# A change to a kernel

A Trainium2 kernel in raw Bass. Each change is traced through the code before it is run; then its result is given, and at the end why.

## The inputs

From the reference program:

~~~python
kernel_name = 'mk_adj_preln_d4_adj_r2_19f644'
~~~

The reference program's inputs, by name, type and shape:

~~~text
x: float32 [8, 1024, 128]
adj: int32 [8, 1024, 1024]
L0_gnn_W: float32 [256, 128]
L0_gnn_b: float32 [128]
L1_gnn_W: float32 [128, 128]
L1_gnn_a: float32 [256, 1]
L2_gnn_W: float32 [128, 128]
L2_gnn_a: float32 [32]
L2_gnn_bias: float32 [128]
L3_gnn_a_0: float32 [128, 1]
L3_gnn_a_1: float32 [128, 1]
L3_gnn_a_2: float32 [128, 1]
L3_gnn_a_3: float32 [128, 1]
~~~

## The kernel

This version passes the check below. Parts that the changes do not touch are left out, as marked.

~~~python
from contextlib import ExitStack
import concourse.bass as bass
from concourse import mybir
ALU = mybir.AluOpType
ACT = mybir.ActivationFunctionType
AX = mybir.AxisListType
F32 = mybir.dt.float32
BF16 = mybir.dt.bfloat16
I32 = mybir.dt.int32
U16 = mybir.dt.uint16
P = 128
EPS = 1e-5
FIRST = 25
HEADS = 8
KINDS = 4
NEG = -float(2 ** 66)
LOWEST = -3.0e38
SLOPE1, SLOPE2, SLOPE3 = 0.4, 0.2, 0.2
PAD = 16
def graph_layers(nc, x, adj, W0, b0, W1, a1, W2, a2, bias2, a3, out):
    B, N, D = x.shape
    T = N // P
    HALF = N // 2
    HID = D // HEADS
    STRIDE = N + PAD
    ROUNDS = -(-FIRST // 8)
    PARTS = (range(0, (FIRST + 1) // 2), range((FIRST + 1) // 2, FIRST))
    LOADS = 7 + HEADS + KINDS
    QUAD = 4
    ROWS = T + HEADS * T
    GROUPS = ROWS // QUAD
    SLOTS = 2 * HEADS
    A_H0, A_H1, A_PARTS1, A_MASK1, A_H2, A_PARTS2 = 0, 1, 2, 3, 3 + T // 2, 4 + T // 2
    A_S2, A_MASK2 = A_PARTS2 + 1, A_PARTS2 + 2
    A_BACK = A_MASK2 + HEADS * T // 2
    A_H3, A_L3 = A_BACK + 1, A_BACK + 2
    A_USES = A_L3 + 2 * T
    B_AGG, B_ADJ, B_U1, B_MASK1 = 0, 1, 1 + T // 2, 2 + T // 2
    B_U2 = B_MASK1 + T // 2
    B_MASK2 = B_U2 + HEADS // 2
    B_BACK = B_MASK2 + HEADS * T // 2
    B_L3 = B_BACK + 1
    B_USES = B_L3 + 2 * T
    C_ADJ, C_S1, C_U2, C_L2, C_L3 = 0, T // 2, T // 2 + 1, T // 2 + 1 + HEADS // 2, T // 2 + 2 + HEADS // 2
    C_USES = C_L3 + T
    O_L0, O_V1, O_L1, O_V2, O_L2, O_L3 = range(6)
    O_USES = O_L3 + T
    hrows = nc.dram_tensor("hrows", [B * STRIDE, D], F32, kind="Internal").ap()
    x_view = x.rearrange("b (t p) f -> b p t f", p=P)
    out_view = out.rearrange("b (t p) f -> b p t f", p=P)
    def flat(ap):
        return ap.rearrange("p a f -> p (a f)")
    with ExitStack() as ctx:
        def sb(name, shape, dt):
            return ctx.enter_context(nc.sbuf_tensor(name, shape, dt))
        def psum(name, shape, dt):
            return ctx.enter_context(nc.psum_tensor(name, shape, dt))
        def sem(name):
            return ctx.enter_context(nc.semaphore(name))
        identity = sb("identity", [P, P], F32)
        identity16 = sb("identity16", [P, P], BF16)
        ones = sb("ones", [P, P], F32)
        ones16 = sb("ones16", [P, 1], BF16)
# ... lines 64 to 78 left out
        xg = sb("xg", [P, T, D], F32)
        h = sb("h", [P, T, D], F32)
        hT = sb("hT", [D, N], F32)
        s = sb("s", [P, T, D], F32)
        adj_nat = sb("adj_nat", [P, 2, T, N], BF16)
        adj_turned = sb("adj_turned", [P, T, N], BF16)
        agg = sb("agg", [P, T, D], F32)
        U = sb("U", [P, HEADS, N], F32)
        W = sb("W", [P, SLOTS, N], F32)
        V = sb("V", [P, T, HEADS], F32)
# ... lines 89 to 95 left out
        key = sb("key", [P, N], F32)
        top = sb("top", [P, 8 * ROUNDS], F32)
        index = sb("index", [P, 2, FIRST], I32)
        near = sb("near", [P, FIRST, D], F32)
        near_max = sb("near_max", [P, D], F32)
# ... lines 101 to 117 left out
        squares = sb("squares", [P, 1], F32)
        beyond = sb("beyond", [P, 1], F32)
# ... lines 120 to 122 left out
        aggT = W[:, 7, :]
# ... lines 124 to 126 left out
        psA = psum("psA", [P, N], F32)
        psB = psum("psB", [P, N], F32)
        psC = psum("psC", [P, N], F32)
        acc = psum("acc", [P, N], F32)
        consts_loaded = sem("consts_loaded")
        all_x_loaded = sem("all_x_loaded")
        rows_stored = sem("rows_stored")
        graph_loaded = sem("graph_loaded")
        adj_in_loaded = [sem(f"adj_in_loaded{q}") for q in range(2)]
        out_stored = sem("out_stored")
        gathered = [sem(f"gathered{c}") for c in range(2)]
# ... lines 138 to 149 left out
        hT_ready = sem("hT_ready")
        adj_nat_ready = sem("adj_nat_ready")
        adj_turned_ready = sem("adj_turned_ready")
        adj_keyed = sem("adj_keyed")
        near_used = [sem(f"near_used{c}") for c in range(2)]
        index_ready = sem("index_ready")
        agg_ready = sem("agg_ready")
        aggT_ready = sem("aggT_ready")
        A_full, A_free = sem("A_full"), sem("A_free")
        B_full, B_free = sem("B_full"), sem("B_free")
        C_full, C_free = sem("C_full"), sem("C_free")
        O_full, O_free = sem("O_full"), sem("O_free")
# ... lines 162 to 176 left out
        beyond_ready = sem("beyond_ready")
# ... lines 178 to 182 left out
        passed = sem("passed")
        block = ctx.enter_context(nc.Block())
        @block.sync
        def _(sp):
# ... lines 187 to 195 left out
            loads += [(a3_cols[:, k:k + 1], a3[k]) for k in range(KINDS)]
            sp.wait_ge(cleared, 2)
            for b in range(B):
                sp.dma_start(W[:, b, :].rearrange("p (t f) -> p t f", t=T), x_view[b]).then_inc(all_x_loaded, 16)
            for dst, src in loads:
                sp.dma_start(dst, src).then_inc(consts_loaded, 16)
            def load_adj_tile(b, t):
                if not isinstance(b, int) or b * T + t >= 2:
                    sp.wait_ge(adj_keyed, b * T + (t - 1))
                    sp.wait_ge(adj_nat_ready, b * T + (t - 1))
                sp.dma_start(adj_in[:, t % 2, :], adj[b, t * P:(t + 1) * P, :]).then_inc(adj_in_loaded[t % 2], 16)
            load_adj_tile(0, 0)
            load_adj_tile(0, 1)
            sp.wait_ge(first_h, B)
            for b in range(B):
                sp.dma_start(hrows[b * STRIDE:b * STRIDE + N, :].rearrange("(t p) f -> p t f", p=P),
                             U[:, b, :].rearrange("p (t f) -> p t f", t=T)).then_inc(rows_stored, 16)
            sp.wait_ge(zeroed, 3)
            for b in range(B):
                sp.dma_start(hrows[b * STRIDE + N:(b + 1) * STRIDE, :], zeros[:]).then_inc(rows_stored, 16)
            for t in range(2, T):
                load_adj_tile(0, t)
            sp.wait_ge(rows_stored, 2 * B * 16)
            def graph(b, prep):
                sp.dma_start(xg[:], x_view[b]).then_inc(graph_loaded, 16)
                sp.dma_start(h[:], hrows[bass.ds(b * STRIDE, N), :].rearrange("(t p) f -> p t f", p=P))\
                    .then_inc(graph_loaded, 16)
                if prep:
                    for t in range(T):
                        load_adj_tile(b + 1, t)
                sp.wait_ge(x_updated, b * 4 + 4)
                sp.dma_start(out_view[b], xg[:]).then_inc(out_stored, 16)
                sp.wait_ge(out_stored, b * 16 + 16)
                sp.sem_inc(passed, 1)
            with sp.Fori(0, B - 1) as b:
                graph(b, True)
            graph(B - 1, False)
        @block.gpsimd
        def _(pool):
            nc.gpsimd.memset(identity[:], 0.0).then_inc(zeroed, 1)
            nc.gpsimd.memset(identity16[:], 0.0).then_inc(zeroed, 1)
            nc.gpsimd.memset(zeros[:], 0.0).then_inc(zeroed, 1)
            nc.gpsimd.memset(ones[:], 1.0).then_inc(consts_made, 1)
            nc.gpsimd.memset(ones16[:], 1.0).then_inc(consts_made, 1)
            pool.wait_ge(zeroed, 3)
            for m in (identity, identity16):
# ... lines 242 to 247 left out
            for part in range(3):
                pool.wait_ge(consts_made, 4 + part)
                rows = pick[32 * part:32 * part + HEADS, :, :]
                nc.gpsimd.affine_select(out=rows, in_=rows, compare_op=ALU.not_equal, fill=1.0, base=0,
# ... lines 252 to 273 left out
        def _(dve):
            def norm_stats(xv, ready, made, count, scaled):
# ... lines 276 to 285 left out
                nc.vector.scalar_tensor_tensor(out=minus_mean[:], in0=mean_var[:, :, 0], scalar=-1.0,
                                               in1=rstd[:], op0=ALU.mult, op1=ALU.mult).then_inc(scaled, 1)
            for b in range(B):
                dve.wait_ge(all_x_loaded, B * 16)
# ... lines 290 to 305 left out
                dve.drain()
            dve.drain()
            nc.vector.memset(peak[:], 0.0).then_inc(weights_made, 1)
            def neighbour_list(b, t, q):
                dve.wait_ge(adj_in_loaded[q], b * (16 * T // 2) + (t - q) * 8 + 16)
                dve.sem_inc(passed, 1)
                nc.vector.scalar_tensor_tensor(out=key[:], in0=adj_in[:, q, :], scalar=0.0, in1=countdown[:],
                                               op0=ALU.not_equal, op1=ALU.mult).then_inc(adj_keyed, 1)
                dve.drain()
                for r in range(ROUNDS):
                    nc.vector.max(out=top[:, 8 * r:8 * r + 8], in_=key[:])
                    dve.drain()
                    if r < ROUNDS - 1:
                        nc.vector.match_replace(out=key[:], in_to_replace=top[:, 8 * r:8 * r + 8],
                                                in_values=key[:], imm_value=0.0)
                        dve.drain()
                nc.vector.tensor_scalar(index[:, q, :], top[:, 0:FIRST], -1.0, row_base[:, bass.ds(b, 1)],
                                        ALU.mult, ALU.add).then_inc(index_ready, 1)
            def neighbour_max(b, t):
                row = agg[:, bass.ds(t, 1), :].rearrange("p a f -> p (a f)")
                dve.drain()
                for c, part in enumerate(PARTS):
                    size = len(part) * 16
                    dve.wait_ge(gathered[c], b * (T * size) + t * size + size)
                    nc.vector.reduce_max(row if c == 0 else near_max[:],
                                         near[:, part.start:part.stop, :].rearrange("p k f -> p f k"),
                                         AX.X).then_inc(near_used[c], 1)
                dve.drain()
                nc.vector.tensor_tensor(row, row, near_max[:], ALU.max).then_inc(agg_ready, 1)
            neighbour_list(0, 0, 0)
            for t in range(1, T):
                neighbour_list(0, t, t % 2)
                neighbour_max(0, t - 1)
            def normalise(b, layer):
                norm_stats(xg[:], var_ready, std_ready, b * 3 + layer, scale_ready)
            def split_left(b, layer, slope, heads, o_use):
                dve.wait_ge(O_full, b * O_USES + o_use + 1)
                u = acc[:, 0:T * heads].rearrange("p (t h) -> p t h", h=heads)
                v = acc[:, T * heads:2 * T * heads].rearrange("p (t h) -> p t h", h=heads)
                nc.vector.tensor_scalar(V[:, :, 0:heads], v, 1.0 - slope, None, ALU.mult).then_inc(v_ready, 1)
                nc.vector.tensor_scalar(su[:, :, 0:heads], u, slope, None, ALU.mult)
                if layer == 1:
                    nc.vector.tensor_tensor(near_max[:], acc[:, HALF:HALF + P], identity[:], ALU.mult)
                    dve.drain()
                    nc.vector.reduce_sum(squares[:], near_max[:], AX.X)
                    dve.drain()
                    nc.vector.tensor_tensor(beyond[:], squares[:], acc[:, HALF + P:HALF + P + 1],
                                            ALU.not_equal).then_inc(beyond_ready, 1)
                else:
                    nc.vector.tensor_copy(many_kinds[:], acc[0:1, HALF:HALF + 1]).then_inc(many_kinds_ready, 1)
                dve.drain()
                dve.sem_inc(O_free, 1)
                src = su
                for part in range(3):
                    dst = parts[:, :, 32 * part:32 * part + heads]
                    last = nc.vector.tensor_copy(dst, src[:, :, 0:heads])
                    if part < 2:
                        dve.drain()
                        nc.vector.tensor_tensor(rest[:, :, 0:heads], src[:, :, 0:heads], dst, ALU.subtract)
                        dve.drain()
                        src = rest
                last.then_inc(parts_ready, 1)
            def score_row(b, n, slot, a_first, b_first):
                full, free, ps, count = ((A_full, A_free, psA, b * A_USES + a_first),
                                         (B_full, B_free, psB, b * B_USES + b_first))[slot % 2]
                dve.wait_ge(row_relu, b * ROWS + n)
                dve.wait_ge(full, count)
                dve.sem_inc(passed, 1)
                col = slot % 8
                nc.vector.tensor_tensor_reduce(out=W[:, slot, :], in0=W[:, slot, :], in1=ps[:], scale=1.0,
                                               scalar=LOWEST, op0=ALU.add, op1=ALU.max,
                                               accum_out=peak[:, col:col + 1]).then_inc(free, 1)
            def shifts(lo):
                nc.vector.tensor_scalar(minus_max[:, lo:lo + 4], peak[:, lo:lo + 4], -1.0, None,
                                        ALU.mult).then_inc(shift_ready, 1)
            def update_x(src, b, layer):
                nc.vector.tensor_tensor(flat(xg[:]), src, flat(xg[:]), ALU.add).then_inc(x_updated, 1)
            def graph(b, prep):
                neighbour_max(b, T - 1)
                dve.wait_ge(graph_loaded, b * 32 + 32)
                dve.wait_ge(O_full, b * O_USES + O_L0 + 1)
                nc.vector.scalar_tensor_tensor(out=flat(xg[:]), in0=acc[:], scalar=0.0, in1=flat(xg[:]),
                                               op0=ALU.max, op1=ALU.add).then_inc(x_updated, 1)
                dve.wait_ge(x_updated, b * 4 + 1)
                dve.sem_inc(O_free, 1)
# ... lines 391 to 397 left out
                for g in range(2):
                    for jt in range(4 * g, 4 * g + 4):
# ... lines 400 to 403 left out
                        nc.vector.tensor_scalar(mask_rows[:, jt % 2, :], adj_turned[:, jt, :], 0.0, NEG,
                                                ALU.is_le, ALU.mult).then_inc(masks_ready, 1)
                        if jt >= 4 * g + 1:
                            score_row(b, jt, jt - 1, A_MASK1 + (jt - 1) // 2 + 1, B_MASK1 + (jt - 1) // 2 + 1)
# ... lines 408 to 411 left out
                for jt in range(T):
                    nc.vector.tensor_scalar(adj_turned[:, jt, :], adj_turned[:, jt, :], 0.0, NEG,
                                            ALU.is_equal, ALU.mult).then_inc(masks_ready, 1)
                dve.wait_ge(s_ready, b * 2 + 1)
                for g in range(2):
# ... lines 417 to 427 left out
                update_x(gelu_out, b, 1)
                dve.wait_ge(x_updated, b * 4 + 2)
                normalise(b, 2)
                split_left(b, 2, SLOPE2, HEADS, O_V2)
                if prep:
                    neighbour_max(b + 1, 1)
                    neighbour_list(b + 1, 3, 1)
                dve.wait_ge(s_ready, b * 2 + 2)
                def scale_s(jt, lo):
                    dve.wait_ge(row_probs, b * ROWS + jt * HEADS + (T + lo + QUAD))
                    nc.vector.reciprocal(inv_total[:, lo:lo + 4], total[:, lo:lo + 4])
                    dve.drain()
                    cols = slice(lo * HID, (lo + 4) * HID)
                    nc.vector.tensor_tensor(
                        s_now[:, cols].rearrange("p (h e) -> p h e", h=4),
                        s[:, bass.ds(jt, 1), cols].rearrange("p a (h e) -> p (a h) e", h=4),
                        inv_total[:, lo:lo + 4].unsqueeze(2).to_broadcast([P, 4, HID]), ALU.mult).then_inc(s_scaled, 1)
                def score_tiles(quad, more):
                    before = None
                    for c in range(4):
                        jt = quad * 4 + c
                        for lo in (0, 4):
                            for hd in range(lo, lo + QUAD):
                                if hd == lo + 2 and before:
                                    scale_s(*before)
                                    before = None
                                score_row(b, jt * HEADS + (T + hd + 1), (c % 2) * HEADS + hd,
                                          jt * (HEADS // 2) + (A_MASK2 + hd // 2 + 1),
                                          jt * (HEADS // 2) + (B_MASK2 + hd // 2 + 1))
                            before = (jt, lo)
                            dve.drain()
                            shifts(lo)
                        if c % 2 == 0:
                            more(quad * 2 + c // 2, c // 2)
                    scale_s(*before)
                def next_lists(n, q):
                    if prep:
                        neighbour_max(b + 1, n + 2)
                        neighbour_list(b + 1, n + 4, q)
                dve.sem_inc(passed, 1)
                with dve.Fori(0, T // 4) as quad:
                    score_tiles(quad, next_lists)
                for q, (ps, full, count, free) in enumerate(((psA, A_full, b * A_USES + A_BACK + 1, A_free),
                                                             (psB, B_full, b * B_USES + B_BACK + 1, B_free))):
                    dve.wait_ge(full, count)
# ... lines 473 to 481 left out
                if prep:
                    neighbour_max(b + 1, T - 2)
                dve.wait_ge(hT_ready, b * 4 + 4)
                def scale_left(it, q):
                    dve.wait_ge(B_full, b * B_USES + it * 2 + (B_L3 - 2))
                    for k in range(KINDS):
                        last = nc.vector.tensor_scalar(scaledT[:, q, k, :], hT[:, bass.ds(it * P, P)],
                                                       a3_cols[:, k:k + 1], None, ALU.mult)
                    last.then_inc(left_scaled, 1)
# ... lines 491 to 514 left out
                def finish_rows(it, q):
                    dve.wait_ge(probs3, b * T + it + 1)
                    nc.vector.reciprocal(inv_total3[:, q:q + 1], total3[:, q:q + 1])
                    dve.drain()
                    dve.wait_ge(O_full, b * O_USES + it + (O_L3 + 1))
                    xt = xg[:, bass.ds(it, 1), :].rearrange("p a f -> p (a f)")
                    nc.vector.scalar_tensor_tensor(out=xt, in0=acc[:, q * HALF:q * HALF + D], scalar=inv_total3[:, q:q + 1],
                                                   in1=xt, op0=ALU.mult, op1=ALU.add).then_inc(O_free, 1)
                def prepare_single(it, half, q):
                    nat = adj_nat[:, bass.ds(b % 2, 1), bass.ds(it, 1), :].rearrange("p c a n -> p (c a n)")
                    full, count = ((A_full, b * A_USES + half + A_L3), (B_full, b * B_USES + half + B_L3))[q]
                    dve.wait_ge(full, count)
                    nc.vector.tensor_scalar(mask_rows[:, q, :], nat, 1.0, NEG, ALU.not_equal, ALU.mult)
                    nc.vector.tensor_scalar(scaledT[:, q, 0, :], hT[:, bass.ds(it * P, P)], a3_cols[:, 0:1], None,
                                            ALU.mult)
                    dve.drain()
                    dve.sem_inc(left_scaled, 1)
                def single_row(it, half, q):
                    full, count, free, ps = ((A_full, b * A_USES + half + (A_L3 + 1), A_free, psA),
                                             (B_full, b * B_USES + half + (B_L3 + 1), B_free, psB))[q]
                    dve.wait_ge(relu3, b * T + it + 1)
                    dve.wait_ge(full, count)
                    dve.sem_inc(passed, 1)
                    nc.vector.tensor_tensor_reduce(out=W[:, q, :], in0=W[:, q, :], in1=ps[:], scale=1.0,
                                                   scalar=LOWEST, op0=ALU.add, op1=ALU.max,
                                                   accum_out=peak3[:, q:q + 1]).then_inc(free, 1)
                    dve.drain()
                    nc.vector.tensor_scalar(minus_max3[:, q:q + 1], peak3[:, q:q + 1], -SLOPE3, None,
                                            ALU.mult).then_inc(selected, 1)
# ... lines 544 to 585 left out
        def _(act):
# ... lines 587 to 594 left out
            def take_adj(b, t, q):
                act.wait_ge(adj_in_loaded[q], b * (16 * T // 2) + (t - q) * 8 + 16)
                dst = adj_nat[:, bass.ds(b % 2, 1), bass.ds(t, 1), :].rearrange("p c a n -> p (c a n)")
                nc.scalar.copy(dst, adj_in[:, q, :]).then_inc(adj_nat_ready, 1)
            for t in range(T):
                take_adj(0, t, t % 2)
            def graph(b, prep):
                def turn(full, count, src, dst, free, ready, ready_count):
                    act.wait_ge(full, count)
                    nc.scalar.copy(dst, src).then_inc(ready, 1)
                    act.wait_ge(ready, ready_count)
                    act.sem_inc(free, 1)
                turn(A_full, b * A_USES + A_H0 + 1, psA[:], hT[:], A_free, hT_ready, b * 4 + 1)
                turn(B_full, b * B_USES + B_AGG + 1, psB[:], aggT, B_free, aggT_ready, b + 1)
                for jt in range(T):
                    ps, full, free, uses, first = ((psB, B_full, B_free, B_USES, B_ADJ),
                                                   (psC, C_full, C_free, C_USES, C_ADJ))[jt % 2]
                    turn(full, b * uses + first + jt // 2 + 1, ps[:], adj_turned[:, jt, :], free,
                         adj_turned_ready, b * T + jt + 1)
                def normalise(layer, a_use):
                    act.wait_ge(var_ready, b * 3 + layer)
                    nc.scalar.activation(std[:], var_eps[:], ACT.Sqrt).then_inc(std_ready, 1)
                    act.wait_ge(scale_ready, b * 3 + layer)
                    for t in range(T):
                        last = nc.scalar.activation(h[:, t, :], xg[:, t, :], ACT.Relu, bias=minus_mean[:, t:t + 1],
                                                    scale=rstd[:, t:t + 1])
                    last.then_inc(h_ready, 1)
                    turn(A_full, b * A_USES + a_use + 1, psA[:], hT[:], A_free, hT_ready, b * 4 + layer + 1)
                def relus(n, slots, slope, u, v_col):
                    for slot in slots:
                        nc.scalar.activation(W[:, slot, :], u(slot), ACT.Relu, bias=v_col(slot),
                                             scale=(1.0 - slope) / slope).then_inc(row_relu, 1)
                def probabilities(group, slots):
                    act.wait_ge(shift_ready, b * GROUPS + group)
                    for slot in slots:
                        col = slot % 8
                        nc.scalar.activation(W[:, slot, :], W[:, slot, :], ACT.Exp, bias=minus_max[:, col:col + 1],
                                             accum_out=total[:, col:col + 1]).then_inc(row_probs, 1)
                def turn_parts(a_use, layer):
                    turn(A_full, b * A_USES + a_use + 1, psA[0:96, 0:HALF].bitcast(BF16), part_rows[:], A_free,
                         part_rows_ready, b * 2 + layer)
# ... lines 636 to 664 left out
                    def group_slots(g):
                        return range(4 * (g % 4), 4 * (g % 4) + 4)
                    def group_relus(g):
                        jt, lo = quad * 4 + g // 2, 4 * (g % 2)
                        act.wait_ge(row_used, b * ROWS + jt * HEADS + (lo + QUAD))
                        relus(0, group_slots(g), SLOPE2, lambda slot: U[:, slot % HEADS, :],
                              lambda slot: V[:, bass.ds(jt, 1), slot % HEADS:slot % HEADS + 1].rearrange("p a e -> p (a e)"))
# ... lines 672 to 686 left out
                def probabilities3(it, q, scale):
                    act.wait_ge(selected, b * T + it + 1)
                    nc.scalar.activation(W[:, q, :], W[:, q, :], ACT.Exp, bias=minus_max3[:, q:q + 1], scale=scale,
                                         accum_out=total3[:, q:q + 1]).then_inc(probs3, 1)
                    act.wait_ge(O_full, b * O_USES + it + (O_L3 - 1))
                    turn(C_full, b * C_USES + it + (C_L3 + 1), psC[:], flat(probsT[q]), C_free, probsT_ready,
                         b * T + it + 1)
                def single_relu(it, half, q):
                    full, count, ps = ((A_full, b * A_USES + half + (A_L3 + 1), psA),
                                       (B_full, b * B_USES + half + (B_L3 + 1), psB))[q]
                    act.wait_ge(full, count)
                    act.wait_ge(C_full, b * C_USES + it + (C_L3 - 1))
                    nc.scalar.activation(W[:, q, :], ps[:], ACT.Relu, scale=(1.0 - SLOPE3) / SLOPE3).then_inc(relu3, 1)
# ... lines 700 to 723 left out
        def _(pe):
# ... lines 725 to 729 left out
            pe.wait_ge(consts_loaded, LOADS * 16)
            def mm(dst, lhsT, rhs, start=True, stop=True):
                return nc.tensor.matmul(dst, lhsT, rhs, start=start, stop=stop, skip_group_check=True)
            def turn_tiles(dst, src, full):
                for t in range(T):
                    last = nc.tensor.transpose(dst[:, t * P:(t + 1) * P], src(t), identity[:])
                last.then_inc(full, 1)
            def graph(b):
                pe.wait_ge(graph_loaded, b * 32 + 32)
                pe.wait_ge(A_free, b * A_USES + A_H0 + 1)
                turn_tiles(psA, lambda t: h[:, t, :], A_full)
                pe.wait_ge(agg_ready, b * T + T)
                pe.wait_ge(B_free, b * B_USES + B_AGG + 1)
                turn_tiles(psB, lambda t: agg[:, t, :], B_full)
                pe.wait_ge(hT_ready, b * 4 + 1)
                pe.wait_ge(aggT_ready, b + 1)
                pe.wait_ge(O_free, b * O_USES + O_L0 + 1)
                for t in range(T):
                    dst = acc[:, t * D:(t + 1) * D]
                    mm(dst, hT[:, t * P:(t + 1) * P], w0_own[:], True, False)
                    mm(dst, aggT[:, t * P:(t + 1) * P], w0_agg[:], False, False)
                    last = mm(dst, ones[0:1, :], b0_row[:], False, True)
                last.then_inc(O_full, 1)
                pe.wait_ge(adj_nat_ready, b * T + T)
                pe.wait_ge(O_free, b * O_USES + O_V1 + 1)
                for jt in range(T):
                    ps, full, free, uses, first = ((psB, B_full, B_free, B_USES, B_ADJ),
                                                   (psC, C_full, C_free, C_USES, C_ADJ))[jt % 2]
                    pe.wait_ge(free, b * uses + (first + jt // 2 + 1))
                    for it in range(T):
                        tile = adj_nat[:, bass.ds(b % 2, 1), it, jt * P:(jt + 1) * P].rearrange("p c n -> p (c n)")
                        last = mm(ps[:, it * P:(it + 1) * P], tile, identity16[:])
                        mm(acc[:, HALF:HALF + P], tile, tile, jt == it == 0, False)
                        mm(acc[:, HALF + P:HALF + P + 1], tile, ones16[:], False, False)
                    last.then_inc(full, 1)
                def turn_h(layer, a_use):
                    pe.wait_ge(h_ready, b * 3 + layer)
                    pe.wait_ge(A_free, b * A_USES + a_use + 1)
                    turn_tiles(psA, lambda t: h[:, t, :], A_full)
                    pe.wait_ge(hT_ready, b * 4 + layer + 1)
                def spread(ps, rep, full):
                    for c in range(2):
                        last = mm(ps[:, c * HALF:(c + 1) * HALF], rep, hT[:, c * HALF:(c + 1) * HALF])
                    last.then_inc(full, 1)
                def split_rows(a_use, layer):
                    pe.wait_ge(parts_ready, b * 2 + layer)
                    pe.wait_ge(A_free, b * A_USES + a_use + 1)
                    dst = psA[0:96, 0:HALF].bitcast(BF16)
                    for t in range(T):
                        last = nc.tensor.transpose(dst[:, t * P:(t + 1) * P], parts[:, t, :], identity16[:])
                    last.then_inc(A_full, 1)
                    pe.wait_ge(part_rows_ready, b * 2 + layer)
                def spread_parts(ps, hd, full):
                    for c in range(2):
                        last = mm(ps[:, c * HALF:(c + 1) * HALF], pick[:, hd, :], part_rows[:, c * HALF:(c + 1) * HALF])
                    last.then_inc(full, 1)
                def masked_left(ps, hd, mask, full):
                    for c in range(2):
                        cols = slice(c * HALF, (c + 1) * HALF)
                        mm(ps[:, cols], pick[:, hd, :], part_rows[:, cols], True, False)
                    for c in range(2):
                        cols = slice(c * HALF, (c + 1) * HALF)
                        last = mm(ps[:, cols], identity16[:], mask(cols), False, True)
                    last.then_inc(full, 1)
                def start_sums(acc, row):
                    for t in range(T):
                        mm(acc[:, t * D:(t + 1) * D], ones[0:1, :], row, t * D % HALF == 0, False)
                def project(ps, weight, full, at=0):
                    n = weight.shape[1]
                    for t in range(T):
                        last = mm(ps[:, at + t * n:at + (t + 1) * n], hT[:, t * P:(t + 1) * P], weight)
                    if full:
                        last.then_inc(full, 1)
                turn_h(1, A_H1)
                project(acc, w1_left[:], None)
                project(acc, w1_right[:], O_full, T)
                pe.wait_ge(C_free, b * C_USES + C_S1 + 1)
                project(psC, w1[:], C_full)
                split_rows(A_PARTS1, 1)
                pe.wait_ge(B_free, b * B_USES + B_U1 + 1)
                spread_parts(psB, 0, B_full)
                for jt in range(T):
# ... lines 812 to 815 left out
                    masked_left(ps, 0, lambda cols: mask_rows[:, jt % 2, cols], full)
                pe.wait_ge(O_free, b * O_USES + O_L1 + 1)
                start_sums(acc, zeros[0:1, :])
                for g in range(2):
# ... lines 820 to 848 left out
                    def group_masks(g):
                        jt, lo = quad * 4 + g // 2, 4 * (g % 2)
                        for hd in range(lo, lo + QUAD):
                            ps, full, free, uses, first = ((psA, A_full, A_free, A_USES, A_MASK2),
                                                           (psB, B_full, B_free, B_USES, B_MASK2))[hd % 2]
                            pe.wait_ge(free, b * uses + jt * (HEADS // 2) + (first + hd // 2 + 1))
                            masked_left(ps, hd, lambda cols: adj_turned[:, bass.ds(jt, 1), cols]
                                        .rearrange("p a n -> p (a n)"), full)
                    def group_sums(g):
                        jt, lo = quad * 4 + g // 2, 4 * (g % 2)
                        pe.wait_ge(s_scaled, b * GROUPS + quad * 8 + (g + 3))
                        dst = (acc, psC)[g % 2]
                        for q in range(QUAD):
                            for c in range(2):
                                last = mm(dst[32 * q:32 * q + HID, c * HALF:(c + 1) * HALF],
                                          s_now[:, (lo + q) * HID:(lo + q + 1) * HID],
                                          W[:, 4 * (g % 4) + q, c * HALF:(c + 1) * HALF], False, False)
                            last.then_inc(row_used, 1)
# ... lines 867 to 880 left out
                def scores(it, q):
                    pe.wait_ge(left_scaled, b * T + it + 1)
                    for k in range(KINDS):
                        ps, full, free, uses, first = ((psA, A_full, A_free, A_USES, A_L3),
                                                       (psB, B_full, B_free, B_USES, B_L3))[k % 2]
                        pe.wait_ge(free, b * uses + it * 2 + (first + k // 2 + 1))
                        spread(ps, scaledT[:, q, k, :], full)
                def combine(it, q, meanwhile=None):
                    pe.wait_ge(probs3, b * T + it + 1)
                    pe.wait_ge(C_free, b * C_USES + it + (C_L3 + 1))
                    turn_tiles(psC, lambda t: W[:, q, t * P:(t + 1) * P], C_full)
                    if meanwhile:
                        meanwhile()
                    pe.wait_ge(probsT_ready, b * T + it + 1)
                    pe.wait_ge(O_free, b * O_USES + it + O_L3)
                    for jt in range(T):
                        last = mm(acc[:, q * HALF:q * HALF + D], probsT[q][:, jt, :], h[:, jt, :], jt == 0, jt == T - 1)
                    last.then_inc(O_full, 1)
                def single_scores(it, half, q):
                    ps, full, free, count = ((psA, A_full, A_free, b * A_USES + half + (A_L3 + 1)),
                                             (psB, B_full, B_free, b * B_USES + half + (B_L3 + 1)))[q]
                    pe.wait_ge(left_scaled, b * T + it + 1)
                    pe.wait_ge(free, count)
                    for c in range(2):
                        cols = slice(c * HALF, (c + 1) * HALF)
                        mm(ps[:, cols], scaledT[:, q, 0, :], hT[:, cols], True, False)
                    for c in range(2):
                        cols = slice(c * HALF, (c + 1) * HALF)
                        last = mm(ps[:, cols], identity16[:], mask_rows[:, q, cols], False, True)
                    last.then_inc(full, 1)
# ... lines 911 to 935 left out
_INS = ['x', 'adj', 'L0_gnn_W', 'L0_gnn_b', 'L1_gnn_W', 'L1_gnn_a', 'L2_gnn_W', 'L2_gnn_a', 'L2_gnn_bias',
        'L3_gnn_a_0', 'L3_gnn_a_1', 'L3_gnn_a_2', 'L3_gnn_a_3']
def kernel(**inputs):
# ... lines 939 to 943 left out
    for name in _INS:
        a = _np.ascontiguousarray(inputs[name])
        arrays[f"in_{name}_dram"] = a
        args.append(nc.dram_tensor(f"in_{name}_dram", a.shape, mybir.dt.from_np(a.dtype), kind="ExternalInput").ap())
    out = nc.dram_tensor("out_0_dram", inputs['x'].shape, F32, kind="ExternalOutput").ap()
# ... lines 949 to 952 left out
~~~

## The check

Each version is built for the chip and then run in the instruction-level simulator with its race detector on. The run must end, and the outputs must be finite and agree with the reference within bounds. A version can fail by a data race, a semaphore race, a deadlock, NaN or inf, wrong values, a read of memory that it has not written, or a refusal by the build. The simulator fills memory that was never written with NaN and refuses most reads of bytes that still belong to an earlier tile.

## Change 1, to the kernel above

~~~diff
--- before.py
+++ after.py
@@ -30,12 +30,12 @@
     ROWS = T + HEADS * T
     GROUPS = ROWS // QUAD
     SLOTS = 2 * HEADS
-    A_H0, A_H1, A_PARTS1, A_MASK1, A_H2, A_PARTS2 = 0, 1, 2, 3, 3 + T // 2, 4 + T // 2
+    A_VALUES, A_H0, A_H1, A_PARTS1, A_MASK1, A_H2, A_PARTS2 = 0, 1, 2, 3, 4, 4 + T // 2, 5 + T // 2
     A_S2, A_MASK2 = A_PARTS2 + 1, A_PARTS2 + 2
     A_BACK = A_MASK2 + HEADS * T // 2
     A_H3, A_L3 = A_BACK + 1, A_BACK + 2
     A_USES = A_L3 + 2 * T
-    B_AGG, B_ADJ, B_U1, B_MASK1 = 0, 1, 1 + T // 2, 2 + T // 2
+    B_ADJ, B_AGG, B_U1, B_MASK1 = 0, T // 2, 1 + T // 2, 2 + T // 2
     B_U2 = B_MASK1 + T // 2
     B_MASK2 = B_U2 + HEADS // 2
     B_BACK = B_MASK2 + HEADS * T // 2
@@ -131,7 +131,8 @@
         consts_loaded = sem("consts_loaded")
         all_x_loaded = sem("all_x_loaded")
         rows_stored = sem("rows_stored")
-        graph_loaded = sem("graph_loaded")
+        x_loaded = sem("x_loaded")
+        h_loaded = sem("h_loaded")
         adj_in_loaded = [sem(f"adj_in_loaded{q}") for q in range(2)]
         out_stored = sem("out_stored")
         gathered = [sem(f"gathered{c}") for c in range(2)]
@@ -216,17 +217,26 @@
             for t in range(2, T):
                 load_adj_tile(0, t)
             sp.wait_ge(rows_stored, 2 * B * 16)
+            def load_x(b):
+                sp.dma_start(xg[:], x_view[b]).then_inc(x_loaded, 16)
+            def load_h(b):
+                sp.dma_start(h[:], hrows[bass.ds(b * STRIDE, N), :].rearrange("(t p) f -> p t f", p=P))\
+                    .then_inc(h_loaded, 16)
             def graph(b, prep):
-                sp.dma_start(xg[:], x_view[b]).then_inc(graph_loaded, 16)
-                sp.dma_start(h[:], hrows[bass.ds(b * STRIDE, N), :].rearrange("(t p) f -> p t f", p=P))\
-                    .then_inc(graph_loaded, 16)
                 if prep:
                     for t in range(T):
                         load_adj_tile(b + 1, t)
                 sp.wait_ge(x_updated, b * 4 + 4)
+                if prep:
+                    sp.sem_inc(passed, 1)
+                    load_h(b + 1)
                 sp.dma_start(out_view[b], xg[:]).then_inc(out_stored, 16)
                 sp.wait_ge(out_stored, b * 16 + 16)
                 sp.sem_inc(passed, 1)
+                if prep:
+                    load_x(b + 1)
+            load_h(0)
+            load_x(0)
             with sp.Fori(0, B - 1) as b:
                 graph(b, True)
             graph(B - 1, False)
@@ -306,32 +316,42 @@
                 dve.drain()
             dve.drain()
             nc.vector.memset(peak[:], 0.0).then_inc(weights_made, 1)
-            def neighbour_list(b, t, q):
+            def list_keys(b, t, q):
                 dve.wait_ge(adj_in_loaded[q], b * (16 * T // 2) + (t - q) * 8 + 16)
                 dve.sem_inc(passed, 1)
                 nc.vector.scalar_tensor_tensor(out=key[:], in0=adj_in[:, q, :], scalar=0.0, in1=countdown[:],
                                                op0=ALU.not_equal, op1=ALU.mult).then_inc(adj_keyed, 1)
-                dve.drain()
-                for r in range(ROUNDS):
-                    nc.vector.max(out=top[:, 8 * r:8 * r + 8], in_=key[:])
-                    dve.drain()
-                    if r < ROUNDS - 1:
-                        nc.vector.match_replace(out=key[:], in_to_replace=top[:, 8 * r:8 * r + 8],
-                                                in_values=key[:], imm_value=0.0)
-                        dve.drain()
+            def list_round(r):
+                dve.drain()
+                nc.vector.max(out=top[:, 8 * r:8 * r + 8], in_=key[:])
+                if r < ROUNDS - 1:
+                    dve.drain()
+                    nc.vector.match_replace(out=key[:], in_to_replace=top[:, 8 * r:8 * r + 8],
+                                            in_values=key[:], imm_value=0.0)
+            def list_index(b, q):
+                dve.drain()
                 nc.vector.tensor_scalar(index[:, q, :], top[:, 0:FIRST], -1.0, row_base[:, bass.ds(b, 1)],
                                         ALU.mult, ALU.add).then_inc(index_ready, 1)
+            def neighbour_list(b, t, q):
+                list_keys(b, t, q)
+                for r in range(ROUNDS):
+                    list_round(r)
+                list_index(b, q)
+            def max_part(b, t, c):
+                row = agg[:, bass.ds(t, 1), :].rearrange("p a f -> p (a f)")
+                part = PARTS[c]
+                size = len(part) * 16
+                dve.drain()
+                dve.wait_ge(gathered[c], b * (T * size) + t * size + size)
+                nc.vector.reduce_max(row if c == 0 else near_max[:],
+                                     near[:, part.start:part.stop, :].rearrange("p k f -> p f k"),
+                                     AX.X).then_inc(near_used[c], 1)
+                if c == 1:
+                    dve.drain()
+                    nc.vector.tensor_tensor(row, row, near_max[:], ALU.max).then_inc(agg_ready, 1)
             def neighbour_max(b, t):
-                row = agg[:, bass.ds(t, 1), :].rearrange("p a f -> p (a f)")
-                dve.drain()
-                for c, part in enumerate(PARTS):
-                    size = len(part) * 16
-                    dve.wait_ge(gathered[c], b * (T * size) + t * size + size)
-                    nc.vector.reduce_max(row if c == 0 else near_max[:],
-                                         near[:, part.start:part.stop, :].rearrange("p k f -> p f k"),
-                                         AX.X).then_inc(near_used[c], 1)
-                dve.drain()
-                nc.vector.tensor_tensor(row, row, near_max[:], ALU.max).then_inc(agg_ready, 1)
+                max_part(b, t, 0)
+                max_part(b, t, 1)
             neighbour_list(0, 0, 0)
             for t in range(1, T):
                 neighbour_list(0, t, t % 2)
@@ -344,14 +364,7 @@
                 v = acc[:, T * heads:2 * T * heads].rearrange("p (t h) -> p t h", h=heads)
                 nc.vector.tensor_scalar(V[:, :, 0:heads], v, 1.0 - slope, None, ALU.mult).then_inc(v_ready, 1)
                 nc.vector.tensor_scalar(su[:, :, 0:heads], u, slope, None, ALU.mult)
-                if layer == 1:
-                    nc.vector.tensor_tensor(near_max[:], acc[:, HALF:HALF + P], identity[:], ALU.mult)
-                    dve.drain()
-                    nc.vector.reduce_sum(squares[:], near_max[:], AX.X)
-                    dve.drain()
-                    nc.vector.tensor_tensor(beyond[:], squares[:], acc[:, HALF + P:HALF + P + 1],
-                                            ALU.not_equal).then_inc(beyond_ready, 1)
-                else:
+                if layer == 2:
                     nc.vector.tensor_copy(many_kinds[:], acc[0:1, HALF:HALF + 1]).then_inc(many_kinds_ready, 1)
                 dve.drain()
                 dve.sem_inc(O_free, 1)
@@ -382,7 +395,18 @@
                 nc.vector.tensor_tensor(flat(xg[:]), src, flat(xg[:]), ALU.add).then_inc(x_updated, 1)
             def graph(b, prep):
                 neighbour_max(b, T - 1)
-                dve.wait_ge(graph_loaded, b * 32 + 32)
+                dve.wait_ge(A_full, b * A_USES + A_VALUES + 1)
+                dve.sem_inc(passed, 1)
+                dve.drain()
+                nc.vector.tensor_tensor(near_max[:], psA[:, 0:P], identity[:], ALU.mult)
+                dve.drain()
+                nc.vector.reduce_sum(squares[:], near_max[:], AX.X)
+                dve.drain()
+                nc.vector.tensor_tensor(beyond[:], squares[:], psA[:, HALF:HALF + 1],
+                                        ALU.not_equal).then_inc(beyond_ready, 1)
+                dve.drain()
+                dve.sem_inc(A_free, 1)
+                dve.wait_ge(x_loaded, b * 16 + 16)
                 dve.wait_ge(O_full, b * O_USES + O_L0 + 1)
                 nc.vector.scalar_tensor_tensor(out=flat(xg[:]), in0=acc[:], scalar=0.0, in1=flat(xg[:]),
                                                op0=ALU.max, op1=ALU.add).then_inc(x_updated, 1)
@@ -428,10 +452,11 @@
                 update_x(gelu_out, b, 1)
                 dve.wait_ge(x_updated, b * 4 + 2)
                 normalise(b, 2)
+                if prep:
+                    neighbour_list(b + 1, 3, 1)
                 split_left(b, 2, SLOPE2, HEADS, O_V2)
                 if prep:
                     neighbour_max(b + 1, 1)
-                    neighbour_list(b + 1, 3, 1)
                 dve.wait_ge(s_ready, b * 2 + 2)
                 def scale_s(jt, lo):
                     dve.wait_ge(row_probs, b * ROWS + jt * HEADS + (T + lo + QUAD))
@@ -442,31 +467,41 @@
                         s_now[:, cols].rearrange("p (h e) -> p h e", h=4),
                         s[:, bass.ds(jt, 1), cols].rearrange("p a (h e) -> p (a h) e", h=4),
                         inv_total[:, lo:lo + 4].unsqueeze(2).to_broadcast([P, 4, HID]), ALU.mult).then_inc(s_scaled, 1)
-                def score_tiles(quad, more):
+                def next_list(t, q, step):
+                    if not prep:
+                        return
+                    if step == 0:
+                        max_part(b + 1, t - 2, 0)
+                    elif step == 1:
+                        max_part(b + 1, t - 2, 1)
+                    elif step == 2:
+                        list_keys(b + 1, t, q)
+                    elif step < 3 + ROUNDS:
+                        list_round(step - 3)
+                        if step == 2 + ROUNDS:
+                            list_index(b + 1, q)
+                def score_tiles(quad):
                     before = None
                     for c in range(4):
                         jt = quad * 4 + c
                         for lo in (0, 4):
                             for hd in range(lo, lo + QUAD):
-                                if hd == lo + 2 and before:
-                                    scale_s(*before)
-                                    before = None
+                                if hd == lo + 2:
+                                    if before:
+                                        scale_s(*before)
+                                        before = None
+                                    next_list(quad * 2 + (4 + c // 2), c // 2, c % 2 * 4 + lo // 2)
                                 score_row(b, jt * HEADS + (T + hd + 1), (c % 2) * HEADS + hd,
                                           jt * (HEADS // 2) + (A_MASK2 + hd // 2 + 1),
                                           jt * (HEADS // 2) + (B_MASK2 + hd // 2 + 1))
                             before = (jt, lo)
                             dve.drain()
                             shifts(lo)
-                        if c % 2 == 0:
-                            more(quad * 2 + c // 2, c // 2)
+                            next_list(quad * 2 + (4 + c // 2), c // 2, c % 2 * 4 + lo // 2 + 1)
                     scale_s(*before)
-                def next_lists(n, q):
-                    if prep:
-                        neighbour_max(b + 1, n + 2)
-                        neighbour_list(b + 1, n + 4, q)
                 dve.sem_inc(passed, 1)
                 with dve.Fori(0, T // 4) as quad:
-                    score_tiles(quad, next_lists)
+                    score_tiles(quad)
                 for q, (ps, full, count, free) in enumerate(((psA, A_full, b * A_USES + A_BACK + 1, A_free),
                                                              (psB, B_full, b * B_USES + B_BACK + 1, B_free))):
                     dve.wait_ge(full, count)
@@ -604,13 +639,13 @@
                     nc.scalar.copy(dst, src).then_inc(ready, 1)
                     act.wait_ge(ready, ready_count)
                     act.sem_inc(free, 1)
-                turn(A_full, b * A_USES + A_H0 + 1, psA[:], hT[:], A_free, hT_ready, b * 4 + 1)
-                turn(B_full, b * B_USES + B_AGG + 1, psB[:], aggT, B_free, aggT_ready, b + 1)
                 for jt in range(T):
                     ps, full, free, uses, first = ((psB, B_full, B_free, B_USES, B_ADJ),
                                                    (psC, C_full, C_free, C_USES, C_ADJ))[jt % 2]
                     turn(full, b * uses + first + jt // 2 + 1, ps[:], adj_turned[:, jt, :], free,
                          adj_turned_ready, b * T + jt + 1)
+                turn(A_full, b * A_USES + A_H0 + 1, psA[:], hT[:], A_free, hT_ready, b * 4 + 1)
+                turn(B_full, b * B_USES + B_AGG + 1, psB[:], aggT, B_free, aggT_ready, b + 1)
                 def normalise(layer, a_use):
                     act.wait_ge(var_ready, b * 3 + layer)
                     nc.scalar.activation(std[:], var_eps[:], ACT.Sqrt).then_inc(std_ready, 1)
@@ -735,7 +770,20 @@
                     last = nc.tensor.transpose(dst[:, t * P:(t + 1) * P], src(t), identity[:])
                 last.then_inc(full, 1)
             def graph(b):
-                pe.wait_ge(graph_loaded, b * 32 + 32)
+                pe.wait_ge(adj_nat_ready, b * T + T)
+                pe.wait_ge(A_free, b * A_USES + A_VALUES + 1)
+                for jt in range(T):
+                    ps, full, free, uses, first = ((psB, B_full, B_free, B_USES, B_ADJ),
+                                                   (psC, C_full, C_free, C_USES, C_ADJ))[jt % 2]
+                    pe.wait_ge(free, b * uses + (first + jt // 2 + 1))
+                    for it in range(T):
+                        tile = adj_nat[:, bass.ds(b % 2, 1), it, jt * P:(jt + 1) * P].rearrange("p c n -> p (c n)")
+                        last = mm(ps[:, it * P:(it + 1) * P], tile, identity16[:])
+                        mm(psA[:, 0:P], tile, tile, jt == it == 0, False)
+                        sums = mm(psA[:, HALF:HALF + 1], tile, ones16[:], jt == it == 0, False)
+                    last.then_inc(full, 1)
+                sums.then_inc(A_full, 1)
+                pe.wait_ge(h_loaded, b * 16 + 16)
                 pe.wait_ge(A_free, b * A_USES + A_H0 + 1)
                 turn_tiles(psA, lambda t: h[:, t, :], A_full)
                 pe.wait_ge(agg_ready, b * T + T)
@@ -750,18 +798,6 @@
                     mm(dst, aggT[:, t * P:(t + 1) * P], w0_agg[:], False, False)
                     last = mm(dst, ones[0:1, :], b0_row[:], False, True)
                 last.then_inc(O_full, 1)
-                pe.wait_ge(adj_nat_ready, b * T + T)
-                pe.wait_ge(O_free, b * O_USES + O_V1 + 1)
-                for jt in range(T):
-                    ps, full, free, uses, first = ((psB, B_full, B_free, B_USES, B_ADJ),
-                                                   (psC, C_full, C_free, C_USES, C_ADJ))[jt % 2]
-                    pe.wait_ge(free, b * uses + (first + jt // 2 + 1))
-                    for it in range(T):
-                        tile = adj_nat[:, bass.ds(b % 2, 1), it, jt * P:(jt + 1) * P].rearrange("p c n -> p (c n)")
-                        last = mm(ps[:, it * P:(it + 1) * P], tile, identity16[:])
-                        mm(acc[:, HALF:HALF + P], tile, tile, jt == it == 0, False)
-                        mm(acc[:, HALF + P:HALF + P + 1], tile, ones16[:], False, False)
-                    last.then_inc(full, 1)
                 def turn_h(layer, a_use):
                     pe.wait_ge(h_ready, b * 3 + layer)
                     pe.wait_ge(A_free, b * A_USES + a_use + 1)
@@ -801,6 +837,7 @@
                     if full:
                         last.then_inc(full, 1)
                 turn_h(1, A_H1)
+                pe.wait_ge(O_free, b * O_USES + O_V1 + 1)
                 project(acc, w1_left[:], None)
                 project(acc, w1_right[:], O_full, T)
                 pe.wait_ge(C_free, b * C_USES + C_S1 + 1)
~~~

### Trace

1. Hunks in diff order.
 - Constants: `A_VALUES = 0` is added and the later A indices rise by one; `B_ADJ` and `B_AGG` swap places.
 - Semaphores: `graph_loaded` splits into `x_loaded` and `h_loaded`.
 - SP: `load_h(b + 1)` now follows `x_updated`, and `load_x(b + 1)` follows `out_stored`.
 - DVE helpers: `neighbour_list` is cut into `list_keys`, `list_round` and `list_index`; `neighbour_max` is cut into `max_part`. They touch `key`, `top`, `index`, `near`, `near_max` and `agg`.
 - `split_left`: the `beyond` computation leaves layer 1.
 - DVE `graph`: it computes `beyond` from psA, frees A, then waits on `x_loaded`.
 - DVE layer 2: `neighbour_list(b + 1, 3, 1)` moves above `split_left` and above `neighbour_max(b + 1, 1)`.
 - `score_tiles`: lists are interleaved in steps through `next_list`.
 - ACT: the adjacency turns come before the H0 and AGG turns.
 - PE: the adjacency loop moves first, with its sums in psA; the `O_free` wait for `O_V1` moves before `project`.

2. Index bookkeeping, with N = 1024 and T = 8, as the acc layout (T * D = N, D = 128) gives. A: VALUES 0, H0 1, H1 2, PARTS1 3, MASK1 4..7, H2 8, PARTS2 9. MASK1 takes T/2 = 4 uses, so nothing overlaps. B: ADJ 0..3, AGG 4, U1 5, MASK1 6, with no gap. The old code waited for `A_free >= 1` before the first use, so the baseline is one; VALUES now waits for 1 and H0 for 2. DVE's `dve.sem_inc(A_free, 1)` after a drain supplies the second. The counts agree.

3. PSUM accumulation. `psA[:, 0:P]` lies in psA's first bank and `psA[:, HALF:HALF + 1]` in its second. Both start with `jt == it == 0`, true only for jt = 0, it = 0. The Trainium skill's PSUM page says a first matmul clears the bits of its whole bank; the two sums are in different banks, and the turns with start=True go to psB and psC. In the old code one bank held both sums, so only one start was set. The 64 tile products accumulate as before. `sums.then_inc(A_full, 1)` sits on the last matmul, and the TensorE page states that matmuls complete in program order. DVE reads psA after that wait.

4. Could the new PE order deadlock? PE needs B and C frees, supplied by ACT's turns, which now come first in ACT's graph. At jt = 2, PE waits for the free from ACT's jt = 0 turn, and that turn needs only `B_full`. `adj_nat_ready` for graph b + 1 must already be complete before ACT's adjacency turns in the old order too, since those turns would otherwise block ACT. DVE waits for A_full 1, which comes before PE's `h_loaded` and `agg_ready` waits. No cycle shows.

5. `h` and `xg`. `load_h(b + 1)` follows `x_updated >= b * 4 + 4`. Layer 3's `finish_rows` waits for each `O_full`, raised after PE's matmuls read h, so those reads precede the last x update if it follows these rows; that increment is left out. `load_x(b + 1)` follows the store's wait. DVE no longer waits for h directly, but it waits for the L0 `O_full`, which PE raises after `h_loaded`. ACT's later write of h follows `var_ready`. These close. Moving the acc wait for O_V1 is also sound, because acc is first written after it by `project`.

6. `near_max` and `beyond`. After `neighbour_max(b, T - 1)` there is a `dve.drain()` before `near_max` is overwritten, and drains separate multiply, sum and comparison. All operands are fp32, and each instruction takes at most one PSUM input. `max_part` drains before reusing `near_max`. Closed.

7. Splitting the list. Every max and match_replace pair has a drain on each side, and `list_index` drains first, so the next `list_keys` overwrites `key` after the last max. In `score_tiles`, c = 0 gives steps 0, 1, 2, 3 and c = 1 gives 4, 5, 6, 7. ROUNDS = 4, so steps 3 to 6 are the rounds, with the index at step 6 and step 7 idle. For quad 0, c//2 = 0: t = 4, max of tile 2, then list 4 into q = 0. c//2 = 1: max of tile 3, list 5 into q = 1. For quad 1 the lists are 6 and 7. Both halves of max(t - 2) come before the index of t.

8. That order raises a question about `index`. It has two slots, and tile t uses slot t % 2. `list_index` writes `index[:, q, :]` after no wait on the gathers that read it. Its protection must come from the caller: `max_part` waits for `gathered[0]` and `gathered[1]` of tile t - 2, meaning that the DMAs reading that slot have finished. In the first graph the order is list 1, max 0, list 2, max 1, list 3, which keeps this rule.

9. The moved hunk. The old order was `split_left`, `neighbour_max(b + 1, 1)`, `neighbour_list(b + 1, 3, 1)`. The new order is `neighbour_list(b + 1, 3, 1)`, `split_left`, `neighbour_max(b + 1, 1)`. Tile 3 writes `index[:, 1, :]`, which holds tile 1's 25 row numbers. The wait for tile 1's gathers, for b + 1 = 1 and sizes 13 * 16 = 208 and 12 * 16 = 192, is `gathered[0] >= 8 * 208 + 208 + 208` and `gathered[1] >= 8 * 192 + 192 + 192`. It now stands after the write.

10. Could another wait order it? `adj_in_loaded[1]` for tile 3 rests on SP's waits for `adj_keyed` and `adj_nat_ready`, raised by DVE's key instruction and ACT's copy; neither depends on a gather. `x_updated`, `var_ready`, `std_ready` and `scale_ready` are not gather completions. Gather 2 cannot imply that gather 1 is done at this point, as tile 1's `near_used` has not been raised. Pool's gather lines are left out, so a side signal there cannot be read, but no printed DVE wait uses one. A drain covers DVE only, not the DMA's read of its offsets.

11. Consequence. If the write came before gather 1 was issued, tile 1 would get tile 3's neighbours, giving wrong values. If gather 1 is already in flight or finished in fact, its read of `index[:, 1, :]` and DVE's write still have no semaphore between them. The race detector judges the missing order, so the race is met first, in the first prepared graph, before outputs can be compared.

12. The bank flags, counts and reloads close on their waits. The remaining fault is the tile 3 index write moved above the only printed wait for tile 1's gathers. The forecast is an unordered write against the gather's read in SBUF; the reservation is an unseen signal from Pool.

Verdict before the run: it fails with a data race (chance of passing: 14 in 100).

### Result

The version failed with a data race.

~~~text
RaceCondition: Single-core race (core 0)
WRITE(index) without proper synchronization with prior op READ(index) that updates gathered0 to 1888, but this WRITE only waited on gathered0 >= 1872.
Prior Instruction I-367 :  PL DMACopy out=[dt.float32@near_set:[[3200, 128], [1, 128]]] in=[dt.float32@hrows_set:[[128, 8320], [1, 128]], dt.int32@index_set+25:[[50, 128], [1, 1]], R[Pool_last_index_365]] queue=qPoolDynamic mode=Copy oob_is_err=True cce_op=AluOpType.bypass single_packet=False ant_dge_precooked=False  update:S[gathered0]+=16
Current Instruction I-1233 : DVE TensorScalarPtr out=[dt.int32@index_set+25:[[50, 128], [1, 25]]] in=[dt.float32@top_set:[[32, 128], [1, 25]], -1, dt.float32@row_base_set:R[DVE_tmp_993][[8, 128], [1, 1]]] op0=AluOpType.mult reverse0=False op1=AluOpType.add reverse1=False apply_transpose=False is_tensor_scalar_addr=False is_scalar_tensor_tensor=False is_tensor_tensor_scan=False negate_second_output=False  update:S[index_ready]++1
~~~

## Trying a fix

Step 9 found this: tile 3's `index` write at slot 1 (`index_set+25`) followed only `gathered0 >= 1872`, tile 0's count. Tile 1's first gather raises 1888; its full wait is 2080. Moving `neighbour_max(b + 1, 1)` ahead keeps the list before `split_left`.

~~~diff
--- before.py
+++ after.py
@@ -454,8 +454,7 @@
                 normalise(b, 2)
                 if prep:
+                    neighbour_max(b + 1, 1)
                     neighbour_list(b + 1, 3, 1)
                 split_left(b, 2, SLOPE2, HEADS, O_V2)
-                if prep:
-                    neighbour_max(b + 1, 1)
                 dve.wait_ge(s_ready, b * 2 + 2)
                 def scale_s(jt, lo):
~~~

Both gather waits of tile 1 now stand before the write of slot 1, and layer 2 of `split_left` touches none of `near`, `near_max`, `agg` or `index`. The counts stay the same. The new risk is a deadlock if Pool's left-out lines make tile 1's gathers wait for something that `split_left` raises; that is unlikely. A second fault hidden in the reordered graph start weighs somewhat more. Chance of passing: 83 in 100.

The patched version passed the check.

The run confirms that both waits for tile 1's gathers, placed before the slot's rewrite, cure the race, and the rest of the change passes with them; the patched version was not run on a chip. The counts 1872 and 1888 come from the message; step 9 had found only that tile 1's wait stood after the write. The list stays ahead of `split_left`. What is given up is the freedom to run `split_left` before those gathers finish. The deadlock risk, which rested on Pool's left-out lines, did not appear. No other printed place needs the repair.

## Why change 1 failed

The deciding rule comes from the code: a tile's `index` slot is reused only after the gathers of the tile two before. Before the change, `neighbour_max(b + 1, 1)` stood ahead of the list and gave this order.

A chip is exposed too: the Trainium skill's overview says that engines are independent and meet only through semaphores. If DVE wins, tile 1 gathers tile 3's neighbours. Whether it would win in practice was not run.

The trace in hindsight. The forecast was right, and by the real cause. Step 9 decided it, and its sums come to 2080 and 1920; step 8 gave the slot rule behind it. Step 10 rested partly on Pool lines that are left out; the message settles that doubt, since it finds no sufficient wait before the write. Step 5 left the increment behind `x_updated` open; the patched version keeps those reloads, so the check accepts them, which says nothing further about a chip. Step 2's sizes are right, and the message's 1872, which is 8 * 208 + 208, bears out T = 8.

To carry over. When a producer step is moved past a consumer step in a rotation of slots, check whether the consumer held the only wait for the slot's earlier readers, including DMAs that read the slot as offsets.
